# A change to a kernel

A Trainium2 kernel in raw Bass. Each change is traced through the code before it is run; then its result is given, and at the end why.

## The inputs

The reference program's inputs, by name, type and shape:

~~~text
L0_attn_hidden_states: float32 [8, 512, 512]
L0_attn_w_q: float32 [512, 512]
L0_attn_w_kv: float32 [64, 512]
L0_attn_w_proj: float32 [512, 512]
L0_attn_b_proj: float32 [512]
L0_ffn_gate_w: float32 [32, 512]
L0_ffn_gate_bias: float32 [32]
L0_ffn_fc1_w: float32 [256, 512]
L0_ffn_fc2_w: float32 [512, 256]
L0_ffn_w1: float32 [32, 256, 256]
L0_ffn_w2: float32 [32, 256, 256]
L0_ffn_shared_up_w: float32 [1024, 512]
L0_ffn_shared_down_w: float32 [512, 1024]
~~~

## The kernel

This version passes the check below. Parts that the changes do not touch are left out, as marked.

~~~python
import numpy as np
import concourse.bass as bass
from concourse import mybir
from contextlib import ExitStack
F32 = mybir.dt.float32
F32R = mybir.dt.float32r
U32 = mybir.dt.uint32
I32 = mybir.dt.int32
ALU = mybir.AluOpType
ACT = mybir.ActivationFunctionType
AX = mybir.AxisListType
P = 128
B, S, D = 8, 512, 512
T = B * S
TB = S // P
G = T // P
KC = D // P
NH, HD = 16, 32
LAT, INTER, E = 256, 256, 32
NG, GE = 4, 8
TOPG, TOPK = 2, 8
SH = 1024
LC, IC, SC = LAT // P, INTER // P, SH // P
ROUTED_SCALE = 2.5
EPS = 1e-5
FG = LAT + E
FULL_TILES = T * TOPK // P
SLOT_TILES = FULL_TILES + E
SLOTS = SLOT_TILES * P
ROW = LAT + E + 1
# ... lines 31 to 42 stand in the diff
    (lh, ll), (rh, rl) = lhs, rhs
    pe.matmul(out, ll, rh, start=first, stop=False)
    pe.matmul(out, lh, rl, start=False, stop=False)
    return pe.matmul(out, lh, rh, start=False, stop=last)
def pipeline(eng, stages, turns, per):
    for s in range(per):
        for lag, step in stages:
            if s >= lag:
                step(0, s - lag)
    with eng.Fori(1, turns) as i:
        for s in range(per):
            for lag, step in stages:
                step(i, s - lag)
    for s in range(max(lag for lag, _ in stages)):
        for lag, step in stages:
            if s < lag:
                step(turns, s - lag)
def front(nc, x, consts, fc1g, xnt_hi, xnt_lo, rows, cst, logits):
    with ExitStack() as ctx:
        def sb(name, shape, dt=F32):
            return ctx.enter_context(nc.sbuf_tensor(name, shape, dt))
        def sem(name):
            return ctx.enter_context(nc.semaphore(name))
        R = 2
        ident = cst[:, COL["ident"]]
# ... lines 68 to 84 left out
        w_in, ident_in, cst_in = sem("f_w_in"), sem("f_ident_in"), sem("f_cst_in")
# ... lines 86 to 101 left out
        def first(i):
            return isinstance(i, int) and i == 0
        @block.sync
        def _(sp):
            for s_ in xnt_saved:
                sp.sem_inc(s_, 16 * BASE)
            def load(i, u):
                if not first(i):
                    sp.wait_ge(xn_made, after(i, u - R, TB, TB))
                sp.dma_start(xt[u][:, :, :], x[bass.ds(i * R * S + u * S, S), :].rearrange("(i p) d -> p i d", p=P)
                             ).then_inc(x_in[u], 16)
# ... lines 113 to 122 left out
        def _(act):
            for s_ in (hi_made, half_made, xl_made):
                act.sem_inc(s_, BASE)
            for s_ in xl_saved:
                act.sem_inc(s_, 16 * BASE)
            act.dma_start(wst[:, :, :], fc1g).then_inc(w_in, 16)
            act.dma_start(ident, consts[:, COL["ident"]]).then_inc(ident_in, 16)
            act.dma_start(cst[:, P:NCONST], consts[:, P:NCONST]).then_inc(cst_in, 16)
            act.wait_ge(w_in, 16)
# ... lines 132 to 142 left out
            def latent(i, u):
# ... lines 144 to 150 left out
                act.dma_start(rows[bass.ds(i * R * S + u * S, S), 0:LAT].rearrange("(i p) l -> p i l", p=P),
                              xl[u % R][:, :, 0:LAT]).then_inc(xl_saved[u % R], 16)
# ... lines 153 to 155 left out
        def _(pe):
            pe.sem_inc(xnt_done, BASE)
            pe.sem_inc(fc_done, BASE)
# ... lines 159 to 179 left out
        def _(dve):
            for s_ in (veps_made, xn_made, lo_made, lg_made, chain):
                dve.sem_inc(s_, BASE)
            NC = 3 * TB
            def statistics(i, u):
# ... lines 185 to 189 left out
                dve.sem_inc(passed, 1)
# ... lines 191 to 193 left out
                nc.vector.tensor_scalar(veps[:, :], mv[:, :, 1], EPS, None, ALU.add).then_inc(veps_made, 1)
            def normalise(i, u):
# ... lines 196 to 199 left out
                nc.vector.tensor_tensor(tmp[:, :], tmp[:, :], veps[:, :], ALU.mult).then_inc(chain, 1)
                dve.wait_ge(chain, after(i, u, NC, 10))
                nc.vector.scalar_tensor_tensor(out=tmp[:, :], in0=tmp[:, :], scalar=0.25, in1=half[:, :],
                                               op0=ALU.mult, op1=ALU.add).then_inc(chain, 1)
# ... lines 204 to 206 left out
                for t in range(TB):
                    dve.wait_ge(xnt_done, after(i, u, TB, t + 1 - TB))
                    nc.vector.tensor_scalar(xn[:, t, :], xt[u][:, t, :], mv[:, t, 0:1], rstd[:, t:t + 1],
                                            ALU.subtract, ALU.mult).then_inc(xn_made, 1)
            def low(i, u):
                dve.wait_ge(fc_done, after(i, u - R, TB, TB))
                if not first(i):
                    dve.wait_ge(xnt_saved[u % R], stored(i, u - R))
                for c in range(KC):
                    dve.wait_ge(hi_made, after(i, u, KC, c + 1))
                    nc.vector.tensor_tensor(lo[u % R][:, c, :], pt[c][:, :], hi[u % R][:, c, :].bitcast(F32),
                                            ALU.subtract).then_inc(lo_made, 1)
            def copy_logits(i, u):
                for t in range(TB):
                    dve.wait_ge(xl_made, after(i, u, TB, t + 1))
                    nc.vector.tensor_copy(logits[:, bass.ds(i * R * TB + (u * TB + t), 1), :],
                                          xl[u % R][:, t:t + 1, LAT:FG]).then_inc(lg_made, 1)
# ... lines 224 to 230 stand in the diff
        def sem(name):
            return ctx.enter_context(nc.semaphore(name))
        R, W = 4, 2048
        pieces = []
        for dram, hi, lo in halves:
            for a in range(0, hi.shape[1], W):
                z = min(hi.shape[1], a + W)
                pieces.append((dram[:, a:z], hi[:, a:z], lo[:, a:z], z - a))
        stage = sb("r_stage", [P, R, W])
        tagged = sb("r_tagged", [P, G, ROW - LAT])
# ... lines 241 to 248 left out
        first_g = sb("r_first", [P, G, NG])
        second_g = sb("r_second", [P, G, NG])
        twice_g = sb("r_twice", [P, G, NG])
        beats = sb("r_beats", [P, G, NG, NG])
        ties = sb("r_ties", [P, G, NG, NG])
# ... lines 254 to 257 left out
        before = [sb(f"r_before{i}", [P, G, E]) for i in range(2)]
        count = sb("r_count", [P, E])
        count_i = sb("r_count_i", [P, E], I32)
        tiles = [sb(f"r_tiles{i}", [P, E]) for i in range(2)]
# ... lines 262 to 270 stand in the diff
        chain, b_in, exp_made, picked_made = sem("r_dve_chain"), sem("r_b_in"), sem("r_exp_made"), sem("r_picked_made")
        counted, ones_made, rounded, x_in = sem("r_counted"), sem("r_ones_made"), sem("r_rounded"), sem("r_x_in")
        empty_made, tail_sent = sem("r_empty_made"), sem("r_tail_sent")
        weighed, tagged_saved, named = sem("r_weighed"), sem("r_tagged_saved"), sem("r_named")
        expert_made, expert_saved, copied = sem("r_expert_made"), sem("r_expert_saved"), sem("r_copied")
        block = ctx.enter_context(nc.Block())
        @block.sync
        def _(sp):
            sp.dma_start(bia[:, :], bias.partition_broadcast(P)).then_inc(b_in, 16)
            for to, src in ((xh, xnt_hi), (xlo, xnt_lo)):
                sp.dma_start(to[:, :, :].bitcast(F32), src[0]).then_inc(x_in, 16)
            for k, (dram, hi, lo, n) in enumerate(pieces):
                if k >= R:
                    sp.wait_ge(lo_made, k - R + 1)
                sp.dma_start(stage[:, k % R, 0:n], dram).then_inc(landed[k % R], 16)
            sp.dma_start(proj_in_sb, wproj).then_inc(proj_in, 16)
            for halves_of in (xnt_hi, xnt_lo):
                sp.dma_start(halves_of[B], halves_of[0]).then_inc(copied, 16)
            sp.wait_ge(named, 1)
# ... lines 290 to 297 stand in the diff
            sp.wait_ge(x_in, 32)
        @block.gpsimd
        def _(pool):
            nc.gpsimd.memset(empty[:, :], 0.0).then_inc(empty_made, 1)
            pool.wait_ge(empty_made, 1)
            nc.gpsimd.tensor_copy(empty[:, ROW - 1:ROW].bitcast(U32), cst[:, COL["spare"]]).then_inc(empty_made, 1)
            pool.wait_ge(empty_made, 2)
            pool.dma_start(xs[FULL_TILES * P:SLOTS, :].rearrange("(a p) r -> p a r", p=P),
                           empty[:, :].unsqueeze(1).broadcast_to([P, E, ROW])).then_inc(tail_sent, 16)
            nc.gpsimd.tensor_copy(tagged[:, :, E:E + 1].bitcast(U32), cst[:, COL["token"]].unsqueeze(2)).then_inc(named, 1)
            for k, (dram, hi, lo, n) in enumerate(pieces):
                pool.wait_ge(hi_made, k + 1)
                for a in range(0, n, S):
                    part = slice(a, a + S)
                    last = nc.gpsimd.tensor_tensor(lo[:, part], stage[:, k % R, part], hi[:, part].bitcast(F32), ALU.subtract)
# ... lines 313 to 315 left out
        def _(act):
            nc.scalar.activation(score[:, :, :], logits[:, :, :], ACT.Exp, scale=-1.0).then_inc(exp_made, 1)
            act.wait_ge(ones_made, 1)
            nc.scalar.activation(ones_r[:, :], ones[:, :], ACT.Copy).then_inc(rounded, 1)
            nc.scalar.activation(tri_r[:, :], cst[:, COL["tri"]], ACT.Copy).then_inc(rounded, 1)
            for k, (dram, hi, lo, n) in enumerate(pieces):
                act.wait_ge(landed[k % R], 16 * (k // R + 1))
# ... lines 323 to 332 left out
        def _(dve):
            linked = [0]
            def link(ins):
                linked[0] += 1
                ins.then_inc(chain, 1)
                dve.wait_ge(chain, linked[0])
# ... lines 339 to 363 left out
            earlier = (cst[:, COL["earlier"]].rearrange("p (a b) -> p a b", a=NG).unsqueeze(1)
# ... lines 365 to 382 left out
            dve.sem_inc(picked_made, 1)
            link(nc.vector.tensor_tensor(score[:, :, :], score[:, :, :], picked[:, :, :], ALU.mult))
            link(nc.vector.tensor_reduce(token_sum[:, :], score[:, :, :], AX.X, ALU.add))
            link(nc.vector.reciprocal(token_sum[:, :], token_sum[:, :]))
            link(nc.vector.scalar_tensor_tensor(out=tagged[:, :, 0:E], in0=score[:, :, :], scalar=ROUTED_SCALE,
                                                in1=token_sum[:, :].unsqueeze(2).broadcast_to([P, G, E]),
                                                op0=ALU.mult, op1=ALU.mult))
            dve.sem_inc(weighed, 1)
# ... lines 391 to 397 left out
            for k in (1, 2, 4, 8, 16):
                a, z = before[now], before[1 - now]
                link(nc.vector.tensor_copy(z[:, 0:k, :], a[:, 0:k, :]))
                link(nc.vector.tensor_tensor(z[:, k:G, :], a[:, k:G, :], a[:, 0:G - k, :], ALU.add))
# ... lines 402 to 408 stand in the diff
            now = 0
            for k in (1, 2, 4, 8, 16):
                a, z = tiles[now], tiles[1 - now]
                link(nc.vector.tensor_copy(z[:, 0:k], a[:, 0:k]))
                link(nc.vector.tensor_tensor(z[:, k:E], a[:, k:E], a[:, 0:E - k], ALU.add))
                now = 1 - now
            link(nc.vector.tensor_copy(end[:, :], tiles[now][:, :]))
            link(nc.vector.tensor_tensor(start[:, :], end[:, :], start[:, :], ALU.subtract))
            link(nc.vector.tensor_scalar(start[:, :], start[:, :], float(P), None, ALU.mult))
            link(nc.vector.tensor_tensor(other[:, :, :], earlier_tiles[:, :, :],
                                         start[:, :].unsqueeze(1).broadcast_to([P, G, E]), ALU.add))
            for h in range(2):
                gs = slice(h * G // 2, (h + 1) * G // 2)
                link(nc.vector.tensor_tensor(other[:, gs, :], other[:, gs, :],
                                             pt[h][:, :].rearrange("p (g e) -> p g e", e=E), ALU.add))
            link(nc.vector.scalar_tensor_tensor(out=other[:, :, :], in0=other[:, :, :], scalar=1.0, in1=picked[:, :, :],
                                                op0=ALU.add, op1=ALU.mult))
# ... lines 426 to 428 left out
            link(nc.vector.tensor_scalar(slots_sb[:, :, :], top8[:, :, :], -1.0, None, ALU.add))
            link(nc.vector.tensor_tensor(pad[0][:, :], start[:, :], count[:, :], ALU.add))
            link(nc.vector.tensor_scalar(pad[0][:, :], pad[0][:, :], cst[:, COL["lane"]], None, ALU.add))
            link(nc.vector.scalar_tensor_tensor(out=pad[1][:, :], in0=end[:, :], scalar=float(P), in1=pad[0][:, :],
                                                op0=ALU.mult, op1=ALU.is_le))
# ... lines 434 to 444 stand in the diff
SHALF = S // 2
ROWS = [3, 2, 1, 0]
SPC = [0, 128, 384, 768]
NSP = 10 * P
PTC = {0: (0, 0), 1: (512, 128), 3: (896, 384), 2: (1024, 256)}
# ... lines 450 to 462 left out
def middle(nc, x, bproj, xnt_hi, xnt_lo, xh, xlo, rows, wq, wkv, wproj, wup, wdown, cst, slots_sb, pads_sb, empty, xs, sums, partial):
    with ExitStack() as ctx:
        def sb(name, shape, dt=F32):
            return ctx.enter_context(nc.sbuf_tensor(name, shape, dt))
        def sem(name):
            return ctx.enter_context(nc.semaphore(name))
        def pb(name):
            return ctx.enter_context(nc.psum_tensor(name, [P, S], F32))
        ident = cst[:, COL["ident"]]
        mask = cst[:, COL["mask"]]
# ... lines 473 to 496 left out
        row = [sb(f"m_row{u}", [P, ROW]) for u in range(2)]
# ... lines 498 to 505 left out
        y_step, y_done = sem("m_y_step"), sem("m_y_done")
# ... lines 507 to 515 left out
        row_in = [sem(f"m_row_in{u}") for u in range(2)]
# ... lines 517 to 528 left out
        def _(sp):
            def load_tokens(b, h):
                tok = slice(h * SHALF, (h + 1) * SHALF)
                for to, src, landed in ((xh, xnt_hi, xh_in), (xlo, xnt_lo, xlo_in)):
                    sp.dma_start(to[:, :, tok].bitcast(F32),
                                 src[bass.ds(b, 1)].rearrange("a p c s -> (a p) c s")[:, :, tok]).then_inc(landed, 16)
            def stack(b, c, turn):
                sp.wait_ge(hi_made, at(turn, NQK, QK_AT[f"q{c}"] + 1))
                sp.sem_inc(sp_passed, 1)
# ... lines 538 to 547 left out
            for j in range(HC):
                sp.sem_inc(qs_in[0][j], 16 * BASE - NQ)
                sp.sem_inc(qs_in[1][j], 16 * BASE)
            sp.dma_start(bp[:, :], bproj.partition_broadcast(P)).then_inc(bp_in, 16)
            stack(0, 0, -1)
            with sp.Fori(0, B) as b:
                stack(b, 1, b)
                sp.wait_ge(saved, b * 32 + 16 * BASE)
# ... lines 556 to 564 left out
            for landed, value in (*((a, stacked(B, 0)) for a in qs_in[0]), (xh_in, 32 * B), (xlo_in, 32 * B)):
                sp.wait_ge(landed, value)
        @block.gpsimd
        def _(pool):
            for a in sums:
                pool.dma_start(a[T:T + SPARE, :], empty[:, 0:LAT]).then_inc(zeroed, 16)
            with pool.Fori(0, G // 2) as i:
                def pace(n):
                    pool.wait_ge(exp_done, at(i, PACE, 2 * n))
                    pool.sem_inc(pool_passed, 1)
                def fill(j):
                    pool.indirect_dma_start(out=xs, out_offset=bass.IndirectOffsetOnAxis(ap=pidx[:, j:j + 1], axis=0),
                                            in_=empty[:, :], in_offset=None, bounds_check=SLOTS - 1,
                                            oob_is_err=False).then_inc(pads_sent, 16)
                for a in sums:
                    pool.dma_start(a[bass.ds(i * 2 * P, 2 * P), :].rearrange("(g p) l -> p g l", p=P),
                                   empty[:, 0:LAT].unsqueeze(1).broadcast_to([P, 2, LAT])).then_inc(zeroed, 16)
                for u in range(2):
                    pool.dma_start(row[u][:, :], rows[bass.ds(i * 2 * P + u * P, P), :]).then_inc(row_in[u], 16)
                    nc.gpsimd.tensor_copy(idx[u][:, :].unsqueeze(1),
                                          slots_sb[:, bass.ds(i * 2 + u, 1), :]).then_inc(idx_made[u], 1)
                nc.gpsimd.tensor_copy(pidx[:, :], pads_sb[:, bass.ds(i * 2, 2)]).then_inc(pidx_made, 1)
                for u in range(2):
                    pool.wait_ge(row_in[u], i * 16 + 16)
                    pool.wait_ge(idx_made[u], i + 1)
                    pool.sem_inc(pool_passed, 1)
                    for k in range(TOPK):
                        pace(u * TOPK + k)
                        pool.indirect_dma_start(out=xs, out_offset=bass.IndirectOffsetOnAxis(ap=idx[u][:, k:k + 1], axis=0),
                                                in_=row[u][:, :], in_offset=None).then_inc(sent[u], 16)
                    pool.wait_ge(pidx_made, i + 1)
                    pool.sem_inc(pool_passed, 1)
# ... lines 597 to 600 left out
                pool.sem_inc(pool_passed, 1)
            pool.wait_ge(zeroed, 16 * len(sums) * (1 + G // 2))
        @block.scalar
        def _(act):
            for s_ in (exp_done, relu_made, sqhi_made, ta_out, tb_out, o_out):
                act.sem_inc(s_, BASE)
            act.sem_inc(qk_copied, BASE - 2)
            act.sem_inc(hi_made, BASE - 2)
            act.sem_inc(saved, 16 * BASE)
# ... lines 610 to 632 left out
            def batch(b, first):
                def exps(h, i):
# ... lines 635 to 638 left out
                    cols = sc[:, h % 2, SPC[i]:SPC[i] + (i + 1) * P]
# ... lines 640 to 651 left out
                def keep(c):
                    act.wait_ge(pv_done, at(b, KC, c + 1))
                    act.wait_ge(y_done, at(b, 4, 0))
# ... lines 655 to 688 left out
            def store(b, half, added):
                act.wait_ge(y_out, added)
# ... lines 691 to 695 left out
            act.wait_ge(saved, 16 * (BASE + 2 * B))
        @block.vector
        def _(dve):
            dve.sem_inc(rot_step, BASE - 2 * 3)
            dve.sem_inc(rotated, BASE - 2)
            dve.sem_inc(lo_made, BASE - 2)
            dve.sem_inc(v_made, BASE - 1)
            for s_ in (s_out, inv_made, scaled, sq_made, sqlo_made, res_made, y_out):
                dve.sem_inc(s_, BASE)
            def rotate(b, name, parts=(0, 1)):
# ... lines 706 to 709 left out
                if 0 in parts:
                    dve.wait_ge(qk_copied, at(b, NQK, n + 1))
                    dve.wait_ge(rotated, at(b, NQK, n))
                    dve.sem_inc(dve_passed, 1)
                    nc.vector.stream_shuffle(r_, x_, [(i + HD // 2) % HD for i in range(HD)]).then_inc(rot_step, 1)
                    dve.wait_ge(rot_step, at(b, 3 * NQK, 3 * n + 1))
                    nc.vector.tensor_tensor(x_, x_, cos, ALU.mult).then_inc(rot_step, 1)
                if 1 in parts:
                    nc.vector.tensor_tensor(r_, r_, sin, ALU.mult).then_inc(rot_step, 1)
                    dve.wait_ge(rot_step, at(b, 3 * NQK, 3 * n + 3))
                    nc.vector.tensor_tensor(x_, x_, r_, ALU.add).then_inc(rotated, 1)
            def low_part(b, name):
                dve.wait_ge(hi_made, at(b, NQK, QK_AT[name] + 1))
                dve.wait_ge(rotated, at(b, NQK, QK_AT[name] + 1))
                if name == "kv":
                    nc.vector.tensor_tensor(ks[HD:2 * HD, :], kv[HD:2 * HD, :], ks[HD:2 * HD, :].bitcast(F32),
                                            ALU.subtract).then_inc(lo_made, 1)
                else:
# ... lines 728 to 731 left out
                    nc.vector.tensor_tensor(qlo[:, :], q[:, :], qhi[:, :].bitcast(F32), ALU.subtract).then_inc(lo_made, 1)
# ... lines 733 to 743 left out
            def batch(b, first):
                def mask_and_min(h, i):
# ... lines 746 to 752 left out
                    dve.sem_inc(dve_passed, 1)
# ... lines 754 to 756 left out
                def scale(h):
# ... lines 758 to 760 left out
                    for i in range(TB):
                        cols = sc[:, h % 2, SPC[i]:SPC[i] + (i + 1) * P]
                        last = nc.vector.tensor_scalar(cols, cols, inv[:, h % 2, i:i + 1], None, ALU.mult)
                    last.then_inc(scaled, 1)
                def shared(s):
                    dve.wait_ge(relu_made, at(b, NH, s + 1))
                    dve.wait_ge(sqlo_made, at(b, NH, s))
                    nc.vector.tensor_tensor(sq[:, :], relu[:, :], relu[:, :], ALU.mult).then_inc(sq_made, 1)
# ... lines 769 to 771 left out
                    nc.vector.tensor_tensor(sqlo[:, s % 2, :], sq[:, :], sqhi[:, s % 2, :].bitcast(F32),
                                            ALU.subtract).then_inc(sqlo_made, 1)
# ... lines 774 to 804 left out
            def add_bias(b, i):
# ... lines 806 to 808 left out
                nc.vector.tensor_tensor(res[:, i, :], res[:, i, :], bp[:, :], ALU.add).then_inc(res_made, 1)
            def add_result(b, n):
# ... lines 811 to 814 left out
                else:
                    dve.wait_ge(y_done, at(b, 4, n // 8 * 4 + 2 * k + i - 3))
                    dve.wait_ge(y_out, at(b, 8, n - 3))
                r_ = res[:, 2 * (k % 2) + i, :]
                nc.vector.tensor_tensor(r_, psY[i][:, :], r_, ALU.add).then_inc(y_out, 1)
# ... lines 820 to 824 left out
        def _(pe):
            for s_ in (s_done, t_done, pv_done, y_step, y_done):
                pe.sem_inc(s_, BASE)
            pe.sem_inc(u_done, BASE - 3)
# ... lines 829 to 846 left out
            def queries(b, n):
                cols = slice(n * P, (n + 1) * P)
# ... lines 849 to 858 left out
            def batch(b, first):
                def up(s):
                    tok = slice(s // 8 * SHALF, (s // 8 + 1) * SHALF)
                    cols = slice(s % 8 * P, (s % 8 + 1) * P)
# ... lines 863 to 889 left out
                def transposes(h, g):
# ... lines 891 to 900 left out
                    for bank, j, i in todo:
                        first, query = PTC[j]
# ... lines 903 to 905 left out
                def values(c, key_tiles):
                    last = HC * c + HC - 1
                    for j in key_tiles:
# ... lines 909 to 917 left out
                        first, query = PTC[j]
# ... lines 919 to 952 left out
            def attention_result(b, n):
                pe.wait_ge(y_out, at(b, 8, n // 4 * 8 + n % 4 + 3))
                tok = slice(n % 4 * P, (n % 4 + 1) * P)
                for c in range(KC):
                    mm = pe.matmul(psY[n % 2][:, :], ot[:, c, tok], wproj[:, c, :], start=(c == 0), stop=(c == KC - 1))
                mm.then_inc(y_done, 1)
            for b in range(B):
                batch(b, b == 0)
# ... lines 961 to 970 stand in the diff
        def sem(name):
            return ctx.enter_context(nc.semaphore(name))
        def pb(name):
            return ctx.enter_context(nc.psum_tensor(name, [P, S], F32))
        ident = cst[:, COL["ident"]]
# ... lines 976 to 982 stand in the diff
        ht = [sb(f"e_ht{u}", [P, INTER]) for u in range(2)]
        y = [sb(f"e_y{u}", [P, LAT]) for u in range(NY)]
        fc2_hi, fc2_lo = (sb(f"e_fc2_{n}", [P, LC, D], F32R) for n in ("hi", "lo"))
        early = sb("e_early", [P, NP, D])
        fc2_raw = sb("e_fc2_raw", [P, LC, D])
        w1_f, w2_f = w1_sb[:, :], w2_sb[:, :]
        part = [early[:, g, :] if g < NP else w1_f[:, (g - NP) * D:(g - NP + 1) * D] for g in range(G)]
# ... lines 990 to 1034 stand in the diff
                    sp.wait_ge(sums_in[r], 32 * (g // 2 // RC))
                for n, of in enumerate((a, z)):
                    sp.dma_start(w2_f[:, (n * G + g) * LAT:(n * G + g + 2) * LAT].rearrange("p (g l) -> p g l", g=2),
                                 sums[n][rows, :].rearrange("(g p) l -> p g l", p=P)).then_inc(sums_in[r], 16)
                if g >= NP + 2 * RC:
                    sp.wait_ge(part_in[r], 16 * ((g - NP) // 2 // RC))
                if g >= NP:
                    sp.dma_start(w1_f[:, (g - NP) * D:(g - NP + 2) * D].rearrange("p (g d) -> p g d", g=2),
                                 partial[rows, :].rearrange("(g p) d -> p g d", p=P)).then_inc(part_in[r], 16)
        @block.scalar
        def _(act):
            for s_ in (xt_made, ht_made):
# ... lines 1047 to 1054 stand in the diff
                nc.scalar.activation(xt[u % 2][:, :], psX[u % 2][:, 0:LAT], ACT.Copy).then_inc(xt_made, 1)
            def turned_h(i, u):
# ... lines 1057 to 1063 stand in the diff
                    act.wait_ge(done, g - 1)
                nc.scalar.activation(yhi[g % 2][:, :], psX[g % 2][:, 0:LAT], ACT.Copy).then_inc(yhi_made, 1)
            def store(g):
                act.wait_ge(finished, g + 1)
# ... lines 1068 to 1073 left out
                if g >= 2:
                    store(g - 2)
            act.wait_ge(saved, 16 * G)
        @block.vector
# ... lines 1078 to 1096 stand in the diff
                    dve.wait_ge(turned, g - 1)
                nc.vector.tensor_tensor(total[g % 2][:, :], a[g], z[g], ALU.add).then_inc(total_made, 1)
            def low(g):
                dve.wait_ge(yhi_made, g + 1)
                if g >= 2:
                    dve.wait_ge(done, g - 1)
                nc.vector.tensor_tensor(ylo[g % 2][:, :], psX[g % 2][:, 0:LAT], yhi[g % 2][:, :].bitcast(F32),
                                        ALU.subtract).then_inc(ylo_made, 1)
            def add_partial(g):
                dve.wait_ge(done, g + 1)
                if g < NP:
                    dve.wait_ge(early_in, 16 * NP)
                else:
                    dve.wait_ge(part_in[g // 2 % RC], 16 * ((g - NP) // 2 // RC + 1))
                nc.vector.tensor_tensor(part[g], psY[g % 2][:, :], part[g], ALU.add).then_inc(finished, 1)
            dve.wait_ge(fc2_hi_made, 1)
            nc.vector.tensor_tensor(fc2_lo[:, :, :], fc2_raw[:, :, :], fc2_hi[:, :, :].bitcast(F32),
                                    ALU.subtract).then_inc(fc2_lo_made, 1)
# ... lines 1115 to 1118 left out
                    low(g - 1)
                if g >= 2:
                    add_partial(g - 2)
        @block.gpsimd
# ... lines 1123 to 1159 stand in the diff
                for c in range(IC):
                    mm = pe.transpose(psT[u % 2][:, c * P:(c + 1) * P], relu[u % 2][:, c * P:(c + 1) * P], ident)
                mm.then_inc(h_turned, 1)
            def result(i, u):
# ... lines 1164 to 1171 stand in the diff
                    pe.wait_ge(ylo_made, g - 1)
                else:
                    pe.wait_ge(xt_made, BASE + SLOT_TILES)
                for c in range(LC):
                    mm = pe.transpose(psX[g % 2][:, c * P:(c + 1) * P], total[g % 2][:, c * P:(c + 1) * P], ident)
                mm.then_inc(turned, 1)
            def multiply(g):
# ... lines 1179 to 1181 left out
                else:
                    pe.wait_ge(y_made, BASE + SLOT_TILES)
                if g == 0:
                    pe.wait_ge(fc2_lo_made, 1)
                for c in range(LC):
                    tok = slice(c * P, (c + 1) * P)
# ... lines 1188 to 1195 left out
def constant_table():
    c = np.zeros((P, NCONST), np.float32)
    p = np.arange(P)
    c[:, COL["ident"]] = np.eye(P)
    c[:, COL["tri"]] = np.triu(np.ones((P, P)), 1)
    col = np.arange(S)[None] - (S - P)
    c[:, COL["mask"]] = np.where(col > p[:, None], np.float32(1e38), 0)
    f = np.float32
    inv_freq = f(1) / f(10000) ** (np.arange(0, HD, 2, dtype=f) / f(HD))
    t = np.arange(S, dtype=f)
    freqs = (t[:, None] * inv_freq[None]).astype(f)
    base = ((np.arange(0, HD, 2, dtype=f) + f(0.4 * HD)) / f(1.4 * HD)).astype(f)
    xs = (base[None] ** ((t - S // 2) / f(128))[:, None]).astype(f)
    d = p % HD
    cos, sin, xs = (np.asarray(a[:, d % (HD // 2)].T, np.float64) for a in (np.cos(freqs.astype(np.float64)), np.sin(freqs.astype(np.float64)), xs))
    sign = np.where(d < HD // 2, -1.0, 1.0)[:, None]
    w = float(f(HD ** -0.5))
    c[:, COL["cosq"]], c[:, COL["sinq"]] = -w * cos * xs, -w * sign * sin * xs
# ... lines 1214 to 1230 stand in the diff
        with ExitStack() as inner:
            def sb(name, shape, dt=F32):
                return inner.enter_context(nc.sbuf_tensor(name, shape, dt))
            slots_sb = sb("slots", [P, G, TOPK], U32)
            pads_sb = sb("pads", [P, E], U32)
            empty = sb("empty", [P, ROW])
            halves = {n: tuple(sb(f"{n}_{h}", [P, w.shape[1]], F32R) for h in ("hi", "lo"))
                      for n, w in (("wq", wq), ("wkv", wkv), ("wup", wup), ("wdown", wdown))}
            halves = {n: tuple(a[:, :] for a in pair) for n, pair in halves.items()}
            proj = sb("proj", [P, KC, D])
            xh, xlo = (sb(n, [P, KC, S], F32R) for n in ("xh", "xlo"))
# ... lines 1242 to 1253 stand in the diff
    w = w.transpose(0, 2, 1).reshape(E, LC, P, -1)
    return np.ascontiguousarray(w.transpose(2, 0, 1, 3).reshape(P, -1))
def kernel(L0_attn_hidden_states, L0_attn_w_q, L0_attn_w_kv, L0_attn_w_proj, L0_attn_b_proj, L0_ffn_gate_w,
           L0_ffn_gate_bias, L0_ffn_fc1_w, L0_ffn_fc2_w, L0_ffn_w1, L0_ffn_w2, L0_ffn_shared_up_w,
# ... lines 1258 to 1260 left out
    def a(v):
        return np.asarray(v)
    kv = a(L0_attn_w_kv)
    arrays = {
        "x": np.ascontiguousarray(a(L0_attn_hidden_states).reshape(T, D)),
        "w_fc1_gate": columns(np.concatenate([a(L0_ffn_fc1_w).T, a(L0_ffn_gate_w).T], 1), KC).reshape(P, KC, FG),
        "gate_bias": a(L0_ffn_gate_bias),
        "wq": columns(a(L0_attn_w_q).T, KC),
        "wkv": columns(np.concatenate([kv[:HD], kv[:HD], kv[:HD], kv[HD:]], 0).T, KC),
# ... lines 1270 to 1284 left out
~~~

## The check

Each version is built for the chip and then run in the instruction-level simulator with its race detector on. The run must end, and the outputs must be finite and agree with the reference within bounds. A version can fail by a data race, a semaphore race, a deadlock, NaN or inf, wrong values, a read of memory that it has not written, or a refusal by the build. The simulator fills memory that was never written with NaN and refuses most reads of bytes that still belong to an earlier tile. The race detector takes semaphore waits and drains, with what follows from them, as order. Queue order serves between TensorE's matmuls and transposes, except in the row-tile case below; on another engine it does not order a compute instruction's write after an earlier compute instruction's read, whatever the distance. It also counts as data races, when nothing orders them, two engines on one PSUM bank and 32-partition quadrant, reads included; two matmuls from different row tiles of one tiling mode into one bank and quadrant; and two Pool instructions in which different Q7 cores both read or both write the same 16 partitions, the cores being counted from each operand's start partition. A wait on an engine's compute instruction covers its earlier compute instructions. Most reads of SBUF or PSUM bytes last written under another tensor's name are refused, padding included.

## Change 1, to the kernel above

~~~diff
--- before.py
+++ after.py
@@ -31,12 +31,16 @@
 SPARE = P
 BIG = 3.0e38
 BASE = 16
-WIDTHS = dict(ident=P, tri=P, mask=S, cosq=S, sinq=S, cosk=S, sink=S, token=G, earlier=NG * NG, tile=3, lane=1, spare=1)
+WIDTHS = dict(ident=P, tri=P, mask=S, cosq=S, sinq=S, cosk=S, sink=S, token=G, earlier=NG * NG, tile=6, due=3, lane=1, spare=1)
 COL, _at = {}, 0
 for _n, _w in WIDTHS.items():
     COL[_n] = slice(_at, _at + _w)
     _at += _w
 NCONST = _at
+FLIGHT = 3
+HALF_SUMS = 2 * T
+EXPERT_AT, DUE_AT, END_AT, NTABLE = 0, 3 * P, 6 * P, 6 * P + E
+AHEAD = 5
 def at(i, per, n):
     return i * per + (BASE + n)
 def three(pe, out, lhs, rhs, first, last):
@@ -224,7 +228,7 @@
             dve.wait_ge(whi_made, 1)
             nc.vector.tensor_tensor(wlo[:, :, :], wst[:, :, :], whi[:, :, :].bitcast(F32), ALU.subtract).then_inc(wlo_made, 1)
             pipeline(dve, ((0, statistics), (1, low), (0, normalise), (2, copy_logits)), B // R, R)
-def routing(nc, xnt_hi, xnt_lo, xh, xlo, bias, cst, logits, rows, slots_sb, pads_sb, empty, xs, experts_dram, halves, proj_in_sb, wproj):
+def routing(nc, xnt_hi, xnt_lo, xh, xlo, bias, cst, logits, rows, slots_sb, pads_sb, empty, xs, experts_dram, shifts_dram, halves, proj_in_sb, wproj):
     with ExitStack() as ctx:
         def sb(name, shape, dt=F32):
             return ctx.enter_context(nc.sbuf_tensor(name, shape, dt))
@@ -262,9 +266,14 @@
         start = sb("r_start", [P, E])
         end = sb("r_end", [P, E])
         pad = [sb(f"r_pad{i}", [P, E]) for i in range(2)]
-        owner = sb("r_owner", [P, 3, E])
-        expert_f = sb("r_expert_f", [P, 3])
+        owner = sb("r_owner", [P, 6, E])
+        expert_f = sb("r_expert_f", [P, 6])
         expert_i = sb("r_expert_i", [P, 3], I32)
+        due_f = sb("r_due_f", [P, 3])
+        due_i = sb("r_due_i", [P, 3], I32)
+        shift_i = sb("r_shift_i", [P, 3], I32)
+        shift_f = sb("r_shift_f", [P, 3])
+        end_i = sb("r_end_i", [P, E], I32)
         pt = [ctx.enter_context(nc.psum_tensor(f"r_pt{c}", [P, S], F32)) for c in range(4)]
         landed = [sem(f"r_landed{r}") for r in range(R)]
         hi_made, lo_made, proj_in = sem("r_hi_made"), sem("r_lo_made"), sem("r_proj_in")
@@ -290,8 +299,11 @@
             sp.wait_ge(weighed, 1)
             sp.dma_start(rows[:, LAT:ROW].rearrange("(g p) r -> p g r", p=P), tagged[:, :, :]).then_inc(tagged_saved, 16)
             sp.wait_ge(expert_made, 1)
-            sp.dma_start(experts_dram.rearrange("(p q) -> p q", p=P), expert_i[:, :]).then_inc(expert_saved, 16)
-            sp.wait_ge(expert_saved, 16)
+            for at_, of in ((EXPERT_AT, expert_i), (DUE_AT, due_i)):
+                sp.dma_start(experts_dram[at_:at_ + 3 * P].rearrange("(p q) -> p q", p=P), of[:, :]).then_inc(expert_saved, 16)
+            sp.dma_start(experts_dram[END_AT:NTABLE].rearrange("(a n) -> a n", a=1), end_i[0:1, :]).then_inc(expert_saved, 16)
+            sp.dma_start(shifts_dram.rearrange("(p q) -> p q", p=P), shift_f[:, :]).then_inc(expert_saved, 16)
+            sp.wait_ge(expert_saved, 64)
             sp.wait_ge(tagged_saved, 16)
             sp.wait_ge(proj_in, 16)
             sp.wait_ge(copied, 32)
@@ -402,7 +414,7 @@
                 now = 1 - now
             earlier_tiles = before[now]
             link(nc.vector.tensor_tensor(count[:, :], earlier_tiles[:, G - 1, :], pt[3][:, (G // 2 - 1) * E:G // 2 * E], ALU.add))
-            link(nc.vector.tensor_scalar(count_i[:, :], count[:, :], float(P - 1), None, ALU.add))
+            link(nc.vector.tensor_scalar(count_i[:, :], count[:, :], 1.0, float(P - 1), ALU.max, ALU.add))
             link(nc.vector.tensor_scalar(count_i[:, :], count_i[:, :], 7, None, ALU.logical_shift_right))
             link(nc.vector.tensor_copy(tiles[0][:, :], count_i[:, :]))
             link(nc.vector.tensor_copy(start[:, :], tiles[0][:, :]))
@@ -434,11 +446,19 @@
             link(nc.vector.scalar_tensor_tensor(out=pad[0][:, :], in0=pad[1][:, :], scalar=float(2 * SLOTS),
                                                 in1=pad[0][:, :], op0=ALU.mult, op1=ALU.add))
             link(nc.vector.tensor_copy(pads_sb[:, :], pad[0][:, :]))
-            link(nc.vector.tensor_tensor(owner[:, :, :], end[:, :].unsqueeze(1).broadcast_to([P, 3, E]),
-                                         cst[:, COL["tile"]].unsqueeze(2).broadcast_to([P, 3, E]), ALU.is_le))
+            link(nc.vector.tensor_tensor(owner[:, :, :], end[:, :].unsqueeze(1).broadcast_to([P, 6, E]),
+                                         cst[:, COL["tile"]].unsqueeze(2).broadcast_to([P, 6, E]), ALU.is_le))
             link(nc.vector.tensor_reduce(expert_f[:, :], owner[:, :, :], AX.X, ALU.add))
             link(nc.vector.tensor_scalar(expert_f[:, :], expert_f[:, :], float(E - 1), None, ALU.min))
-            nc.vector.tensor_copy(expert_i[:, :], expert_f[:, :]).then_inc(expert_made, 1)
+            link(nc.vector.tensor_copy(expert_i[:, :], expert_f[:, 0:3]))
+            link(nc.vector.tensor_tensor(due_f[:, :], expert_f[:, 0:3], expert_f[:, 3:6], ALU.subtract))
+            link(nc.vector.tensor_scalar(due_f[:, :], due_f[:, :], 2.0, 16.0 * E, ALU.is_ge, ALU.mult))
+            link(nc.vector.tensor_tensor(due_f[:, :], due_f[:, :], cst[:, COL["due"]], ALU.add))
+            link(nc.vector.tensor_tensor(due_i[:, :], due_f[:, :], expert_f[:, 0:3], ALU.add))
+            link(nc.vector.tensor_scalar(shift_i[:, :], expert_i[:, :], 1, HALF_SUMS.bit_length() - 1,
+                                         ALU.bitwise_and, ALU.logical_shift_left))
+            link(nc.vector.tensor_copy(shift_f[:, :], shift_i[:, :]))
+            nc.vector.tensor_copy(end_i[:, :], end[:, :]).then_inc(expert_made, 1)
 NSLOT = NH + 2
 PACE = B * NH * TB // (G // 2)
 HC = NH // KC
@@ -961,10 +981,10 @@
             attention_result(B, -2)
             attention_result(B, -1)
 NR = 16
-NY = 4
-WR = 2
-NP, RC = 10, 5
-def experts(nc, w1, w2, fc2, cst, experts_dram, xs, sums, partial, out):
+NY = 2 * FLIGHT
+PER = 48
+NP, RC = 8, 5
+def experts(nc, w1, w2, fc2, cst, experts_dram, shifts_dram, xs, both_sums, sums, partial, out):
     with ExitStack() as ctx:
         def sb(name, shape, dt=F32):
             return ctx.enter_context(nc.sbuf_tensor(name, shape, dt))
@@ -976,7 +996,9 @@
         W = LC * INTER
         w1_sb = sb("e_w1", [P, E * W])
         w2_sb = sb("e_w2", [P, E * W])
-        table = sb("e_table", [1, 3 * P], I32)
+        table = sb("e_table", [1, NTABLE], I32)
+        shifts = sb("e_shifts", [P, 3 * P])
+        where = [sb(f"e_where{u}", [P, 1], U32) for u in range(NY)]
         row = [sb(f"e_row{u}", [P, ROW]) for u in range(NR)]
         xt = [sb(f"e_xt{u}", [P, LAT]) for u in range(2)]
         relu = [sb(f"e_relu{u}", [P, INTER]) for u in range(2)]
@@ -990,45 +1012,56 @@
         a, z = ([w2_f[:, (n * G + g) * LAT:(n * G + g + 1) * LAT] for g in range(G)] for n in range(2))
         total, yhi, ylo = xt, [sb(f"e_yhi{u}", [P, LAT], F32R) for u in range(2)], [sb(f"e_ylo{u}", [P, LAT], F32R) for u in range(2)]
         psX, psH, psT, psY = ([pb(f"e_ps{n}{u}") for u in range(2)] for n in "XHTY")
-        w_in = [sem(f"e_w_in{k}") for k in range(WR)]
+        w_in = [sem(f"e_w_in{k}") for k in range(2)]
         w_ready = sem("e_w_ready")
         table_in = sem("e_table_in")
         passed = sem("e_passed")
         row_in = [sem(f"e_row_in{u}") for u in range(NR)]
         x_turned, h_done, h_turned, y_done = sem("e_x_turned"), sem("e_h_done"), sem("e_h_turned"), sem("e_y_done")
         xt_made, ht_made, relu_made, y_made = sem("e_xt_made"), sem("e_ht_made"), sem("e_relu_made"), sem("e_y_made")
-        added = [sem(f"e_added{u}") for u in range(2)]
+        added = [sem(f"e_added{u}") for u in range(FLIGHT)]
+        shifts_in, where_made = sem("e_shifts_in"), sem("e_where_made")
         early_in, fc2_in, sums_in, part_in = sem("e_early_in"), sem("e_fc2_in"), [sem(f"e_sums_in{r}") for r in range(RC)], [sem(f"e_part_in{r}") for r in range(RC)]
         fc2_hi_made, fc2_lo_made = sem("e_fc2_hi_made"), sem("e_fc2_lo_made")
         total_made, turned, yhi_made, ylo_made = sem("e_total_made"), sem("e_turned"), sem("e_yhi_made"), sem("e_ylo_made")
         done, finished, saved = sem("e_done"), sem("e_finished"), sem("e_saved")
         block = ctx.enter_context(nc.Block())
         def num(i, u, n=0):
-            return i * NR + (BASE + u + n)
-        def sums_done(i, u):
-            return i * (16 * NR // 2) + 16 * (u // 2 + 1)
+            return i * PER + (BASE + u + n)
+        def landed(eng, i, u):
+            eng.wait_ge(added[u % FLIGHT], i * (16 * PER // FLIGHT) + 16 * (u // FLIGHT + 1))
         def first(i, u, n):
-            return isinstance(i, int) and i * NR + u < n
+            return isinstance(i, int) and i * PER + u < n
         @block.sync
         def _(sp):
             sp.dma_start(table[:, :], experts_dram.rearrange("(a n) -> a n", a=1)).then_inc(table_in, 16)
+            def load(k):
+                cols = slice(k * W, (k + 1) * W)
+                sp.dma_start(w1_sb[:, cols], w1[:, cols]).then_inc(w_in[k % 2], 16)
+                sp.dma_start(w2_sb[:, cols], w2[:, cols]).then_inc(w_in[k % 2], 16)
             def arrived(k):
-                sp.wait_ge(w_in[k % WR], 32 * (k // WR + 1))
+                sp.wait_ge(w_in[k % 2], 32 * (k // 2 + 1))
                 sp.sem_inc(w_ready, 1)
-            for k in range(E):
-                cols = slice(k * W, (k + 1) * W)
-                if k >= WR:
-                    arrived(k - WR)
-                sp.dma_start(w1_sb[:, cols], w1[:, cols]).then_inc(w_in[k % WR], 16)
-                sp.dma_start(w2_sb[:, cols], w2[:, cols]).then_inc(w_in[k % WR], 16)
-            for k in range(E - WR, E):
-                arrived(k)
+            for k in range(AHEAD):
+                if k >= 2:
+                    arrived(k - 2)
+                load(k)
+                if k == 1:
+                    sp.dma_start(shifts[:, :], shifts_dram.partition_broadcast(P)).then_inc(shifts_in, 16)
+            arrived(AHEAD - 2)
+            sp.wait_ge(table_in, 16)
+            for k in range(AHEAD, E):
+                arrived(k - 1)
+                end = sp.value_load(table[0:1, END_AT + k - AHEAD:END_AT + k - AHEAD + 1], min_val=1, max_val=SLOT_TILES)
+                sp.wait_ge(y_done, end + BASE)
+                load(k)
+                if k >= E - NP:
+                    g = k - (E - NP)
+                    sp.dma_start(early[:, g, :], partial[g * P:(g + 1) * P, :]).then_inc(early_in, 16)
+            arrived(E - 1)
             sp.dma_start(fc2_raw[:, :, :].rearrange("p c n -> p (c n)"), fc2).then_inc(fc2_in, 16)
-            for g in range(NP):
-                sp.wait_ge(y_done, BASE + 64 + 12 * g)
-                sp.dma_start(early[:, g, :], partial[g * P:(g + 1) * P, :]).then_inc(early_in, 16)
-            for u in range(2):
-                sp.wait_ge(added[u], 16 * SLOT_TILES // 2)
+            for u in range(FLIGHT):
+                landed(sp, 0, SLOT_TILES - FLIGHT + u)
             for g in range(0, G, 2):
                 rows, r = slice(g * P, (g + 2) * P), g // 2 % RC
                 if g >= 2 * RC:
@@ -1047,8 +1080,8 @@
                 act.sem_inc(s_, BASE)
             def load(i, u):
                 if not first(i, u, NR):
-                    act.wait_ge(added[u % 2], sums_done(i, u - NR))
-                act.dma_start(row[u][:, :], xs[bass.ds(i * NR * P + u * P, P), :]).then_inc(row_in[u], 16)
+                    landed(act, i, u - NR)
+                act.dma_start(row[u % NR][:, :], xs[bass.ds(i * (PER * P) + u * P, P), :]).then_inc(row_in[u % NR], 16)
             def turned_x(i, u):
                 act.wait_ge(x_turned, num(i, u, 1))
                 act.wait_ge(h_done, num(i, u, -1))
@@ -1057,7 +1090,7 @@
                 act.wait_ge(h_turned, num(i, u, 1))
                 act.wait_ge(y_done, num(i, u, -1))
                 nc.scalar.activation(ht[u % 2][:, :], psT[u % 2][:, 0:INTER], ACT.Square).then_inc(ht_made, 1)
-            pipeline(act, ((2, turned_x), (4, turned_h), (0, load)), SLOT_TILES // NR, NR)
+            pipeline(act, ((2, turned_x), (4, turned_h), (0, load)), SLOT_TILES // PER, PER)
             def high(g):
                 act.wait_ge(turned, g + 1)
                 if g >= 2:
@@ -1078,19 +1111,29 @@
         def _(dve):
             for s_ in (relu_made, y_made):
                 dve.sem_inc(s_, BASE)
+            dve.sem_inc(where_made, BASE)
             dve.wait_ge(table_in, 16)
+            dve.wait_ge(shifts_in, 16)
             def rectify(i, u):
                 dve.wait_ge(h_done, num(i, u, 1))
                 dve.wait_ge(h_turned, num(i, u, -1))
                 nc.vector.tensor_scalar(relu[u % 2][:, :], psH[u % 2][:, 0:INTER], 0.0, None, ALU.max).then_inc(relu_made, 1)
             def weigh(i, u):
-                e = dve.value_load(table[0:1, bass.ds(i * NR + u, 1)], min_val=0, max_val=E - 1)
+                packed = dve.value_load(table[0:1, bass.ds(i * PER + (DUE_AT + u), 1)], min_val=0, max_val=16 * E * SLOT_TILES)
+                due, e = packed // E, packed % E
+                if not first(i, u, NY):
+                    landed(dve, i, u - NY)
+                if not first(i, u, 2 + FLIGHT):
+                    dve.wait_ge(added[(u - 2) % FLIGHT], due)
+                elif u >= 2:
+                    landed(dve, i, u - 2)
+                dve.wait_ge(row_in[u % NR], i * (16 * PER // NR) + 16 * (u // NR + 1))
+                nc.vector.tensor_scalar(where[u % NY][:, :], row[u % NR][:, ROW - 1:ROW].bitcast(U32),
+                                        shifts[:, bass.ds(i * PER + u, 1)], None, ALU.add).then_inc(where_made, 1)
                 dve.wait_ge(y_done, num(i, u, 1))
-                if not first(i, u, NY):
-                    dve.wait_ge(added[u % 2], sums_done(i, u - NY))
                 nc.vector.tensor_scalar(y[u % NY][:, :], psY[u % 2][:, 0:LAT], row[u % NR][:, bass.ds(e + LAT, 1)], None,
                                         ALU.mult).then_inc(y_made, 1)
-            pipeline(dve, ((1, rectify), (3, weigh)), SLOT_TILES // NR, NR)
+            pipeline(dve, ((1, rectify), (3, weigh)), SLOT_TILES // PER, PER)
             def add_sums(g):
                 dve.wait_ge(sums_in[g // 2 % RC], 32 * (g // 2 // RC + 1))
                 if g >= 2:
@@ -1123,37 +1166,42 @@
         def _(pool):
             def add(i, u):
                 pool.wait_ge(y_made, num(i, u, 1))
-                if not first(i, u, 2):
-                    pool.wait_ge(added[u % 2], sums_done(i, u - 2))
+                pool.wait_ge(where_made, num(i, u, 1))
+                if not first(i, u, FLIGHT):
+                    landed(pool, i, u - FLIGHT)
                 pool.sem_inc(passed, 1)
-                pool.indirect_dma_start(out=sums[u % 2],
-                                        out_offset=bass.IndirectOffsetOnAxis(ap=row[u % NR][:, ROW - 1:ROW].bitcast(U32), axis=0),
-                                        in_=y[u % NY][:, :], in_offset=None, compute_op=ALU.add).then_inc(added[u % 2], 16)
-            pipeline(pool, ((0, add),), SLOT_TILES // NR, NR)
-            for u in range(2):
-                pool.wait_ge(added[u], 16 * SLOT_TILES // 2)
+                pool.indirect_dma_start(out=both_sums,
+                                        out_offset=bass.IndirectOffsetOnAxis(ap=where[u % NY][:, 0:1], axis=0),
+                                        in_=y[u % NY][:, :], in_offset=None, compute_op=ALU.add,
+                                        bounds_check=2 * HALF_SUMS - 1, oob_is_err=False).then_inc(added[u % FLIGHT], 16)
+            pipeline(pool, ((0, add),), SLOT_TILES // PER, PER)
+            for u in range(FLIGHT):
+                landed(pool, 0, SLOT_TILES - FLIGHT + u)
         @block.tensor
         def _(pe):
             for s_ in (x_turned, h_done, h_turned, y_done):
                 pe.sem_inc(s_, BASE)
             pe.wait_ge(table_in, 16)
             def turn_x(i, u):
-                pe.wait_ge(row_in[u], i * 16 + 16)
+                pe.wait_ge(row_in[u % NR], i * (16 * PER // NR) + 16 * (u // NR + 1))
                 for c in range(LC):
                     mm = pe.transpose(psX[u % 2][:, c * P:(c + 1) * P], row[u % NR][:, c * P:(c + 1) * P], ident)
                 mm.then_inc(x_turned, 1)
             expert = {}
             def load_expert(i, u):
-                expert[u % NR] = pe.value_load(table[0:1, bass.ds(i * NR + u, 1)], min_val=0, max_val=E - 1)
+                expert[u % PER] = pe.value_load(table[0:1, bass.ds(i * PER + u, 1)], min_val=0, max_val=E - 1)
+            def load_again(i, u):
+                if u < 0:
+                    load_expert(i, u)
             def product(i, u, w, out, lhs, done):
-                e = expert[u % NR]
+                e = expert[u % PER]
                 for c in range(LC):
                     mm = pe.matmul(out[u % 2][:, 0:INTER], lhs[u % 2][:, c * P:(c + 1) * P],
                                    w[:, bass.ds(e * W + c * INTER, INTER)], start=(c == 0), stop=(c == LC - 1))
                 mm.then_inc(done, 1)
             def hidden(i, u):
                 pe.wait_ge(xt_made, num(i, u, 1))
-                pe.wait_ge(w_ready, expert[u % NR] + 1)
+                pe.wait_ge(w_ready, expert[u % PER] + 1)
                 product(i, u, w1_sb, psH, xt, h_done)
             def turn_h(i, u):
                 pe.wait_ge(relu_made, num(i, u, 1))
@@ -1164,8 +1212,8 @@
                 pe.wait_ge(ht_made, num(i, u, 1))
                 pe.wait_ge(y_made, num(i, u, -1))
                 product(i, u, w2_sb, psY, ht, y_done)
-            pipeline(pe, ((1, load_expert), (0, turn_x), (1, hidden), (3, load_expert), (2, turn_h), (3, result)),
-                     SLOT_TILES // NR, NR)
+            pipeline(pe, ((1, load_expert), (0, turn_x), (1, hidden), (3, load_again), (2, turn_h), (3, result)),
+                     SLOT_TILES // PER, PER)
             def turn(g):
                 pe.wait_ge(total_made, g + 1)
                 if g >= 2:
@@ -1214,17 +1262,21 @@
     c[:, COL["cosk"]], c[:, COL["sink"]] = w * cos / xs, w * sign * sin / xs
     c[:, COL["token"]] = np.arange(G)[None] * P + p[:, None]
     c[:, COL["earlier"]] = np.tril(np.ones((NG, NG)), -1).reshape(1, -1)
-    c[:, COL["tile"]] = np.arange(3)[None] + 3 * p[:, None]
+    tile = np.arange(3)[None] + 3 * p[:, None]
+    c[:, COL["tile"]] = np.concatenate([tile, tile - 2], 1)
+    c[:, COL["due"]] = 16 * E * np.maximum((tile - 2) // FLIGHT, 0)
     c[:, COL["lane"]] = p[:, None]
-    c[:, COL["spare"]] = T + p[:, None]
+    c[:, COL["spare"]] = 4 * HALF_SUMS + p[:, None]
     return c
 def build(nc, x, w_fc1_gate, gate_bias, wq, wkv, wproj, bproj, wup, wdown, w1, w2, wfc2, consts, out):
     xnt_hi = nc.dram_tensor("xnt_hi", (B + 1, P, KC, S), F32, kind="Internal").ap()
     xnt_lo = nc.dram_tensor("xnt_lo", (B + 1, P, KC, S), F32, kind="Internal").ap()
     rows = nc.dram_tensor("rows", (T, ROW), F32, kind="Internal").ap()
     slot_rows = nc.dram_tensor("slot_rows", (SLOTS, ROW), F32, kind="Internal").ap()
-    experts_dram = nc.dram_tensor("tile_experts", (3 * P,), I32, kind="Internal").ap()
-    sums = [nc.dram_tensor(f"sums{u}", (T + SPARE, LAT), F32, kind="Internal").ap() for u in range(2)]
+    experts_dram = nc.dram_tensor("tile_experts", (NTABLE,), I32, kind="Internal").ap()
+    shifts_dram = nc.dram_tensor("tile_shifts", (3 * P,), F32, kind="Internal").ap()
+    both_sums = nc.dram_tensor("sums", (2 * HALF_SUMS, LAT), F32, kind="Internal").ap()
+    sums = [both_sums[u * HALF_SUMS:(u + 1) * HALF_SUMS, :] for u in range(2)]
     partial = nc.dram_tensor("partial", (T, D), F32, kind="Internal").ap()
     with ExitStack() as ctx:
         cst = ctx.enter_context(nc.sbuf_tensor("cst", [P, NCONST], F32))
@@ -1242,12 +1294,12 @@
             with ExitStack() as early:
                 logits = early.enter_context(nc.sbuf_tensor("logits", [P, G, E], F32))
                 front(nc, x, consts, w_fc1_gate, xnt_hi, xnt_lo, rows, cst, logits)
-                routing(nc, xnt_hi, xnt_lo, xh, xlo, gate_bias, cst, logits, rows, slots_sb, pads_sb, empty, slot_rows, experts_dram,
+                routing(nc, xnt_hi, xnt_lo, xh, xlo, gate_bias, cst, logits, rows, slots_sb, pads_sb, empty, slot_rows, experts_dram, shifts_dram,
                         [(w, *halves[n]) for n, w in (("wkv", wkv), ("wq", wq), ("wup", wup), ("wdown", wdown))],
                         proj[:, :, :].rearrange("p c n -> p (c n)"), wproj)
             middle(nc, x, bproj, xnt_hi, xnt_lo, xh, xlo, rows, halves["wq"], halves["wkv"], proj, halves["wup"], halves["wdown"],
                    cst, slots_sb, pads_sb, empty, slot_rows, sums, partial)
-        experts(nc, w1, w2, wfc2, cst, experts_dram, slot_rows, sums, partial, out)
+        experts(nc, w1, w2, wfc2, cst, experts_dram, shifts_dram, slot_rows, both_sums, sums, partial, out)
 def columns(w, chunks):
     return np.ascontiguousarray(w.reshape(chunks, P, -1).transpose(1, 0, 2).reshape(P, -1))
 def per_expert(w):
~~~

### Trace

1. Hunks, in order.
 - Constants: `tile` widens to 6, `due=3` is new; FLIGHT=3, HALF_SUMS=8192, EXPERT_AT/DUE_AT/END_AT=0/384/768, NTABLE=800, AHEAD=5.
 - `routing`: argument `shifts_dram`; buffers `due_f`, `due_i`, `shift_i`, `shift_f`, `end_i`; wider `owner`, `expert_f`.
 - Routing SP: four DMAs on `expert_saved`, wait 64.
 - `count_i`: max with 1 before the rounding.
 - Routing tail: due, shift and end tables.
 - `experts` constants: NY=6, PER=48, NP=8; buffers `table`, `shifts`, `where`; semaphores `added[3]`, `shifts_in`, `where_made`.
 - SP: paced weight loads, early loads, final waits.
 - ACT: row ring under PER. DVE: `weigh`. Pool: add into `both_sums`. PE: `load_again`.
 - Host table and `build`: `spare`, `tile`, `due`, one `sums` tensor cut into halves.

2. Tile counts. T·TOPK/P=256, SLOT_TILES=288, 288/PER=6 turns. 48 is a multiple of 16, 6, 3 and 2, so `u % NR`, `u % NY`, `u % FLIGHT` and `u % 2` agree across turns, negative u included. Could forcing a tile on an empty expert overflow 288? The sum is at most (32768+31+32·127)/128, under 288, so at most 287. An empty expert has pads at `start+0+lane`, all 128 below `end*P`, so its single pad column fills the tile. Tiles from 256 on are pre-filled by the `FULL_TILES * P:SLOTS` DMA. Every read row of `xs` is written.

3. Routing tables. `expert_f` columns 0:3 are for tile t=3p+q, 3:6 for t-2, both clamped to 31. `due_f` becomes 512 where the difference is at least 2, plus 512·max((t-2)//3,0); `due_i` is that plus the expert. Packed is at most 512·96+31, exact in fp32. `shift_i` is (e&1)<<13, since 8192 has bit_length 14; both operations are bitwise with integer immediates on I32. Each result is linked before its reader, and `end_i` carries `expert_made`, which covers its predecessors. The DMAs give 4·16=64, matching the wait. Destinations [0,384), [384,768), [768,800) and the separate shifts tensor are disjoint and cover everything loaded later.

4. Space in `experts`, bytes per partition: w1+w2 131072; table 3200; shifts 1536; where 24; row 16·1156=18496; xt, relu, ht 6144; y 6144; fc2 halves 8192; early 16384; fc2_raw 4096; yhi, ylo 4096; cst 2875·4=11500. Total 210884. The limit the Trainium skill gives on its SBUF page, about 208 KiB, is 212992. Rounding each tensor to 32 bytes adds 168 for `where`, 448 for `row` and 20 for `cst`: 211520. It fits, by about 1.4 KiB. In routing the growth is some 600 bytes and in the middle 24; those totals cannot be formed from the printed lines.

5. SP weight loads. k=0..4: loads 0 and 1 go out, then arrived(0), load 2, arrived(1), load 3, arrived(2), load 4; then arrived(3). k=5: arrived(4), wait `y_done >= end[0]+16`, load 5. k=31: arrived(30), `end[26]`. Last comes arrived(31). Each `w_in[k % 2]` receives 32 per expert, and load(k) follows arrived(k-2), so counts do not mix. Each expert has its own columns, so the wait only paces.
 Can it deadlock? PE reaches result(t) in slot t+3 after hidden(t+2). If t is the last tile of expert k-5, tile t+2 is at most expert k-3 and needs `w_ready >= k-2`. SP has already done arrived(k-1), giving k. No cycle. `end` is at least 1 because of the max, matching `min_val=1`; `table_in` is waited before the value load.

6. Early loads: k=24..31 load g=0..7, 8·16 on `early_in`, and `add_partial` waits `16 * NP`. For g=8, `part_in[4]` waits 16; g=18 has ring 4 again with (10//2)//5=1, so 32. The sender waits 16 before that. w1_f needs 24·512 of 16384 columns. Counts agree.

7. Row ring. `row_in[u % NR]` is waited at i·48+16·(u//16+1). u=0, i=0: 16; u=47, i=0: 48; i=1, u=-1: 48+0=48, ring 15, third load. load(u) waits landed(u-16): i·256+16·((u-16)//3+1). That add waited `y_made`, which follows DVE's reads of the row, `where` included, and follows `y_done` and so PE's transposes. Refills are ordered.

8. `weigh`. Order: load packed, landed(t-6), the due wait, row_in, write `where`, y_done, write `y`. Both rings have 6 slots, and landed(t-6) says the DMA that read them is finished. Pool waits both `y_made` and `where_made`, each based at 16. The `where` operand is U32 plus a [P,1] fp32 pointer scalar; the Vector page states that pointer scalars are read at their own dtype, and sums up to 41087 are exact. `shifts_in` is waited first. `e` is 0..31, so column e+256 is at most 287 of 289.

9. Do three adds in flight collide in `both_sums`? Pool holds add(t) until t-3 has landed, so t, t-1 and t-2 may overlap. Every expert owns a tile, so consecutive tiles differ by 0 or 1: same expert means distinct tokens, neighbours use different halves. t and t-2 may differ by 2, the same half: then due=16·((t-2)//3+1), exactly the completion of t-2 on `added[(t-2)%3]`. Otherwise due=16·((t-2)//3), which is t-5. At t=5 without the flag that is 16, tile 0. For t=2,3,4 `landed(t-2)` is waited always. Only one DMA per semaphore is outstanding, so the 16 increments are unambiguous.
 Would overlap be judged on the whole tensor? In the middle the scatters into `xs` go out with only `pace` between them, so unordered indirect writes to one tensor already pass; rows must be what counts.

10. Pads. `spare` is 32768+p; with a shift it is at most 41087, beyond the bound 16383, so skipped. This avoids the rows of `sums` that are never zeroed; tokens go to 0..4095 or 8192..12287, which the middle zeroes through the two slices. The `fill` scatter already uses the same bounds form; its combination with `compute_op` is not shown elsewhere.

11. Waits closing a cycle? weigh(t) waits add(t-2), which needs weigh(t-2), earlier on DVE. ACT load(s) waits add(s-16), whose turned_h was at slot s-12. rectify(t+2) precedes weigh(t) but depends on hidden(t+2), which precedes result(t) on PE. All waits point backwards.

12. PE registers: body slots 0..2 need experts for u=-3..-1. `load_again` reloads 45, 46, 47 with the current i; result(i,u≥0) uses the load of two slots before in the same body. In the epilogue, s=0..2 again have u<0 and reload. More values are loaded per body than before (51 against 32), though only about three are live at a time; how the builder assigns registers is not printed.

13. End: tiles 285, 286, 287 give 16·96=1536 on each `added`, 288/3=96 adds each. SP then reads the sums and overwrites w2 after all results. Closed.

14. Weighing. No fault found on any path. The riskiest new access is the third accumulating DMA in flight, closed by `dve.wait_ge(added[(u - 2) % FLIGHT], due)` together with the max with 1.0. Remaining doubt is the builder: register expressions `//` and `%`, register count, and bounds with accumulate. The forecast is a pass.

Verdict before the run: it passes the check (chance of passing: 79 in 100).

### Result

The version passed the check. It also gave the right result on a Trainium2 chip.

## Why change 1 passed

A near version failed with a data race:

~~~text
RaceCondition: Single-core race (core 0)
READ(sums) without proper synchronization with prior op WRITE(sums) that updates e_added0 to 1488, but this READ only waited on e_added0 >= 1472. Both are SDMA packets (numbered per (queue, engine) ring, over the whole run, in the order their producers registered them): prior is packet #631 on SWDGE queue 0 (qPoolDynamic) engine 1; current is packet #632 on SWDGE queue 0 (qPoolDynamic) engine 0: different SDMA engines of one queue, and nothing but a waited semaphore orders packets across engines. Remedy: wait the earlier DMA's semaphore before issuing the later one, or keep every packet of one [cut]
[cut]
~~~

From that version to this one:

~~~diff
--- before.py
+++ after.py
@@ -1173,5 +1173,6 @@
                 pool.indirect_dma_start(out=both_sums,
                                         out_offset=bass.IndirectOffsetOnAxis(ap=where[u % NY][:, 0:1], axis=0),
-                                        in_=y[u % NY][:, :], in_offset=None, compute_op=ALU.add).then_inc(added[u % FLIGHT], 16)
+                                        in_=y[u % NY][:, :], in_offset=None, compute_op=ALU.add,
+                                        bounds_check=2 * HALF_SUMS - 1, oob_is_err=False).then_inc(added[u % FLIGHT], 16)
             pipeline(pool, ((0, add),), SLOT_TILES // PER, PER)
             for u in range(FLIGHT):
@@ -1266,5 +1267,5 @@
     c[:, COL["due"]] = 16 * E * np.maximum((tile - 2) // FLIGHT, 0)
     c[:, COL["lane"]] = p[:, None]
-    c[:, COL["spare"]] = T + p[:, None]
+    c[:, COL["spare"]] = 4 * HALF_SUMS + p[:, None]
     return c
 def build(nc, x, w_fc1_gate, gate_bias, wq, wkv, wproj, bproj, wup, wdown, w1, w2, wfc2, consts, out):
~~~

It could most easily break in the trailing tiles. At most 287 of the 288 tiles are owned, so at least the last tile holds only pads, and `ALU.min` with `float(E - 1)` names every trailing tile expert 31. Neighbouring trailing tiles therefore share one half, and `due` raises no flag because their experts do not differ by two.

In the near version their pads all added into rows `T + p` of that half, with up to three adds in flight. Its message fits: 1488 is the 93rd add on `e_added0`, tile 276. The later read knew only 1472, tile 273, which is tile 276's own `landed` wait. The later add is likely tile 277 or 278; the message does not name it.

Here `4 * HALF_SUMS + p` lies beyond `bounds_check=2 * HALF_SUMS - 1`, and `oob_is_err=False` drops the pad, so no shared row remains. Real rows are kept apart by distinct tokens, the two halves and `due`.

The rule is on the Trainium skill's DMA page: an accumulating DMA beside another access of the same bytes must wait for the earlier semaphore. The message reports that such a wait was missing. The kernel before was safe with `T + p` because each half was its own tensor and the add waited `sums_done(i, u - 2)`.

The trace in hindsight. The forecast was right; step 10 holds the decisive fact, that the bound skips the pads, but for a wrong reason.

Step 9, "same expert means distinct tokens", is false for trailing tiles: all are clamped to expert 31 and hold only pads with the same 128 indices.

Step 10, "This avoids the rows of `sums` that are never zeroed", is false of the old spare: `a[T:T + SPARE, :]` zeroes rows 4096 to 4223 of both halves. What is avoided is unordered accumulation there.

Step 14, "closed by", names `due` and the max; without the bound these let the near version race.

The result settles the guesses on the bounds form with `compute_op`, the `//` and `%` expressions, register count, and unprinted space totals.

To carry over. When more accumulating scatters are put in flight over one tensor, check the padding rows and the unowned trailing tiles as well as the real rows: either their indices are dropped by a bound, or they name distinct rows, or a semaphore wait or an explicit drain orders them.
